# A change to a kernel

A Trainium2 kernel in raw Bass. Each change is traced through the code before it is run; then its result is given, and at the end why.

## The inputs

From the reference program:

~~~python
kernel_name = 'mk_xattn_ffn_d1_seqx_r8_c8a8ea'
~~~

The reference program's inputs, by name, type and shape:

~~~text
x: float32 [4, 256, 256]
ctx_1024: float32 [4, 256, 128]
fside_BxSx2_0: float32 [4, 256, 2]
L0_xattn_Wq: float32 [256, 256]
L0_xattn_Wkv: float32 [128, 512]
L0_xattn_Wout: float32 [256, 256]
L0_xattn_bout: float32 [256]
L0_ffn_gate_w: float32 [256, 8]
L0_ffn_up_w: float32 [256, 1024]
L0_ffn_down_w: float32 [1024, 256]
L0_ffn_expert_weight: float32 [256, 256]
L0_ffn_ln_gamma: float32 [256]
L0_ffn_ln_beta: float32 [256]
~~~

## The kernel

This version passes the check below. Parts that the changes do not touch are left out, as marked.

~~~python
import numpy as np
import concourse.bass as bass
from concourse import mybir
from contextlib import ExitStack
PE_ORDER = """
id.3@0 id.3@0 id.3@0 id.3@0 id.3@0 id.3@0 cT.0@0 id.3@1 id.3@1 id.3@1 id.3@1 id.3@1 xT.0.0@1 TR.0@2 K.0@3 id.3@4
id.3@4 id.3@4 id.3@4 xT.0.1@4 Q.0.0@5 V.0@6 Q.0.1@7 TR.1@0 id.3@1 id.3@1 cT.1@1 id.3@2 TR.2@2 xT.1.0@3 B.0.1@45
B.0.4@23 B.0.3@76 B.0.2@01 B.0.6@45 B.0.5@26 V.1@1 MT.0@0 Q.1.0@4 TR.3@6 xT.2.0@1 MT.1@0 K.1@7 id.3@3 cT.2@3 id.3@2
B.1.7@2140 B.2.8@5637 Q.2.0@4 MT.2@2 K.2@1 MT.3@7 id.3@3 xT.3.0@3 B.3.9@0645 B.4.10@2731 PV.0@4 B.5.11@6052
B.6.12@3741 id.3@2 id.3@2 id.3@2 B.7.13@2057 B.8.14@1634 MT.4@7 Q.3.0@2 MT.5@7 PV.1@3 PV.2@1 B.9.15@6027 PV.3@4
B.10.16@3526 MT.6@1 o.0@7 id.3@0 id.3@0 B.11.17@0463 B.12.18@5217 id.3@6 MT.7@6 aT.0@0 PV.4@4 B.14.20@7530 W.0@6
MT.8@1 B.13.19@2405 PV.5@3 B.15.21@7614 B.16.22@0235 MT.9@1 PV.6@7 B.17.23@3014 PV.7@2 B.18.24@5640 B.19.25@3721
x2T.0@0 o.1@5 MT.10@6 PV.8@2 B.20.26@7460 MT.11@1 E.0@3 aT.1@5 B.21.27@0721 PV.9@6 B.22.28@4532 MT.12@7 W.1@1 id.3@6
B.23.29@6247 B.24.30@3015 MT.13@4 PV.10@2 B.25.31@5067 PV.11@3 B.26.32@1426 id.3@5 V.2@5 MT.14@3 x2T.1@7
B.28.34@0241 PV.12@6 B.27.33@3712 up0.0@0 MT.15@6 B.29.35@5231 PV.13@4 B.30.36@7603 MT.16@5 cT.3@1 E.1@4 o.2@0
B.31.37@7635 up1.0@2 MT.17@1 B.32.38@3760 PV.14@4 B.34.40@5120 B.33.39@7634 MT.18@2 PV.15@1 B.35.41@7324
B.36.42@6501 K.3@4 aT.2@7 o.3@3 V.3@2 MT.19@5 B.37.43@0674 up2.0@1 MT.20@5 up3.0@4 W.2@2 B.39.45@3517 B.38.44@6402
PV.16@7 PV.17@4 PV.18@2 B.40.46@6053 B.41.47@7214 aT.3@5 dna.0@6 MT.21@0 PV.19@3 B.42.48@4752 W.3@0 dnb.0 o.4@5
dna.1@7 MT.22@3 B.44.50@1042 PV.20@6 B.43.49@5341 MT.23@2 dnb.1 aT.4@6 MT.24@1 B.46.52@5342 B.45.51@0761 W.4@2
x2T.2@6 PV.21@7 B.47.53@3425 B.48.54@0167 MT.25@5 E.2@4 x2T.3@0 B.49.55@7521 PV.22@3 B.50.56@6027 MT.26@5 E.3@1
x2T.4@4 B.51.57@3026 PV.23@5 PV.24@2 B.52.58@0374 B.53.59@5612 MT.27@7 up0.1@3 MT.28@6 B.54.60@1745 PV.25@0
B.55.61@2634 up2.1@5 MT.29@4 B.56.62@6732 PV.26@1 B.57.63@4536 up1.1@2 MT.30@1 up3.1@3 o.5@4 PV.27@0 B.58.64@6257
B.60.0@34 B.59.0@01 dna.2@7 MT.31@2 aT.5@5 dnb.2 W.5@1 B.64.0@25 B.61.0@06 B.63.0@47 B.62.0@31 dna.3@5 x2T.5@2 E.4@4
o.6@7 PV.29@3 PV.30@1 PV.28@6 PV.31@0 aT.6@7 dnb.3 E.5@3 W.6@1 o.7@2 up1.2@7 aT.7@0 up3.2@6 up0.2@1 W.7@2 up2.2@0
dna.4@7 dna.5@4 x2T.6@6 dnb.4 x2T.7@1 E.6@2 up0.3@5 up2.3@0 up1.3@6 dnb.5 E.7@7 up3.3@1 dna.7@5 dna.6@3 dnb.6 dnb.7
"""
DVE_ORDER = """
bn1.0.0 bn1.0.1 ang nm1.0.0 nm1.0.1 bn1.1.0 dK.k.0 pad.k.0 dQ.q.0.0 pad.q.0.0 lo.k.0 bn1.2.0 bn1.3.0 dQ.q.0.1 rd.0.2
rd.0.3 rd.1.0 rd.1.3 rd.0.1 rd.0.0 rd.2.0 rd.2.3 rd.1.2 rd.1.1 rd.2.2 dQ.q.1.0 rd.2.1 dK.k.1 rd.3.2 rd.3.1 rd.3.0
rd.3.3 dQ.q.2.0 dK.k.2 rd.4.2 rd.4.3 rd.4.0 rd.4.1 rd.5.3 rd.5.2 rd.5.1 rd.5.0 rd.6.3 pad.q.2.0 rd.6.0 pad.k.2
dQ.q.3.0 rd.6.1 rd.6.2 rd.7.2 rd.7.3 rd.7.1 rd.7.0 do.0 rd.8.2 rd.8.1 rd.8.3 rd.8.0 rd.9.1 rd.9.0 dW.0 bn2.0 rd.9.2
rd.9.3 rd.10.2 rd.10.0 rd.10.3 rd.10.1 rd.11.3 nm2.0 rd.11.2 rd.11.1 rd.12.2 rd.11.0 rd.12.3 do.1 rd.12.1 rd.12.0
dE.0 rd.13.2 rd.13.3 rd.13.1 rd.13.0 dW.1 rd.14.2 rd.14.1 rd.14.3 rd.14.0 rd.15.2 bn2.1 rd.15.3 rd.15.0 nm2.1
rd.15.1 rd.16.1 rd.16.3 rd.16.2 rd.16.0 rd.17.2 rd.17.3 rd.17.0 rd.17.1 dE.1 rd.18.2 do.2 rd.18.3 rd.18.1 rd.18.0
rd.19.0 rd.19.2 rd.19.3 rd.19.1 rd.20.3 rd.20.2 rd.20.0 dK.k.3 rd.20.1 rd.21.3 do.3 pad.k.3 sq1.0 rd.21.2 dW.2
rd.22.3 rd.21.1 bn2.2 rd.21.0 nm2.2 rd.22.2 rd.22.0 rd.22.1 rd.23.3 sq3.0 rd.23.0 rd.23.2 dW.3 rd.23.1 bn2.3 dy.0
do.4 nm2.3 rd.24.0 rd.24.1 rd.24.3 rd.24.2 dy.1 rd.25.1 rd.25.2 rd.25.0 dW.4 rd.25.3 bn2.4 rd.26.3 rd.26.1 rd.26.2
rd.26.0 rd.27.2 dE.2 rd.27.3 nm2.4 rd.27.0 dE.3 rd.28.2 rd.27.1 rd.28.3 bn3.0 rd.28.0 rd.29.2 rd.28.1 rd.29.3 bn3.1
rd.29.0 rd.29.1 yg.1 rd.30.3 rd.30.2 yg.0 rd.30.0 rd.30.1 rd.31.2 rd.31.3 do.5 sq3.1 rd.31.1 rd.31.0 fin.0 dy.2
bn3.2 dW.5 bn2.5 nm2.5 fin.1 do.6 dW.6 dE.5 dE.4 do.7 bn2.6 nm2.6 dW.7 dy.3 bn3.3 yg.2 fin.2 sq3.2 bn2.7 sq2.2 nm2.7
dy.4 yg.3 dE.6 fin.3 dy.5 sq0.3 dE.7 bn3.4 sq3.3 sq2.3 bn3.5 yg.5 yg.4 fin.5 fin.4 dy.6 bn3.6 yg.6 dy.7 bn3.7 fin.6
yg.7 fin.7
"""
ACT_ORDER = """
ldx.0.0 ldpos probe ldwq ldx.3.0 stackk.0 acT.0 sin.0 wpermk axT.0.0 aTR.0 wpermq sin.1 axT.0.1 sc.k.0.6 hi.k.0
sc.q.0.0.7 sc.k.0.1 aTR.2 axT.1.0 aV.0 aTR.1 acT.1 hi.q.0.1 sc.q.0.1.3 ldc.2 sc.k.0.0 exptab aV.1 aMT.0 sc.q.0.1.4
axT.2.0 aMT.1 sc.q.0.1.0 aTR.3 acT.2 ex.0.0 ex.0.1 ldvec.0 hi.q.1.0 hi.k.1 ex.0.3 ex.0.2 aMT.2 aMT.3 axT.3.0 ex.1.1
ex.1.0 ex.1.2 ex.1.3 aPV.0 sc.q.1.0.4 ex.2.1 ex.2.3 ex.2.0 ex.2.2 ex.3.0 sc.k.1.5 aMT.4 ex.3.2 ex.3.3 ex.3.1
sc.k.1.4 hi.q.2.0 aMT.5 aPV.1 lddown.2 ldexpert.0 ex.4.0 aPV.2 ex.4.1 aPV.3 ex.4.2 ex.4.3 aMT.6 ex.5.0 ex.5.1 ex.5.2
aaT.0 aMT.7 hi.k.2 ex.5.3 aPV.4 ex.6.3 ex.6.2 sc.q.2.0.3 aMT.8 ex.6.1 ex.6.0 aPV.5 ex.7.0 ex.7.2 aMT.9 ex.7.3 ex.7.1
ex.8.1 ex.8.0 aPV.6 aPV.7 ex.8.2 ex.8.3 ex.9.1 aMT.10 ax2.0 ex.9.0 ex.9.2 aPV.8 aMT.11 ex.9.3 aaT.1 aE.0 ex.10.1
ldvec.1 sc.k.2.3 aPV.9 ex.10.2 aMT.12 ex.10.0 ex.10.3 ex.11.1 ex.11.3 ex.11.0 ex.11.2 aMT.13 aPV.10 hi.q.3.0 ex.12.0
aPV.11 ex.12.1 ex.12.3 ex.12.2 aMT.14 ax2.1 ex.13.3 ex.13.2 aPV.12 aV.2 ex.13.0 sc.q.3.0.4 ex.13.1 aMT.15 aup0.0
ex.14.0 aPV.13 ex.14.2 ex.14.3 aMT.16 ex.14.1 acT.3 ex.15.0 ex.15.1 aE.1 aMT.17 aup1.0 ex.15.3 ex.15.2 aPV.14
ex.16.3 ex.16.0 aMT.18 ex.16.1 ex.16.2 aPV.15 ex.17.0 ex.17.1 ex.17.3 ex.17.2 aaT.2 aMT.19 sc.q.3.0.1 aV.3 aMT.20
aup2.0 hi.k.3 ex.18.1 aup3.0 ex.18.0 ex.18.3 ex.18.2 sc.k.3.2 ex.19.1 ex.19.0 aPV.16 aPV.18 aPV.17 ex.19.2 ex.19.3
sc.k.3.5 ex.20.0 aaT.3 ex.20.1 aMT.21 ex.20.3 aPV.19 sc.q.3.0.0 ex.20.2 aMT.22 ex.21.2 aPV.20 ex.21.0 ex.21.1 aMT.23
ex.21.3 aaT.4 aMT.24 ex.22.1 ex.22.3 ex.22.2 ex.22.0 ax2.2 aPV.21 ex.23.1 ex.23.2 aMT.25 ex.23.3 ex.23.0 ax2.3
ex.24.0 ex.24.1 aE.2 aPV.22 ex.24.3 ex.24.2 aMT.26 ex.25.1 ex.25.0 ax2.4 aPV.23 aE.3 aPV.24 ex.25.3 ex.26.1 aMT.27
ex.26.0 ex.25.2 aMT.28 aup0.1 ex.27.1 ex.26.3 ex.27.0 ex.26.2 aMT.29 aup2.1 ex.27.2 aPV.26 ex.28.0 aPV.25 aup1.1
# ... lines 61 to 64 left out
POOL_ORDER = """
ident stackq.0 stackk.1 rs1.0.0 rs1.0.1 rs1.1.0 vconst.1 vconst.0 nm1.1.0 rs1.2.0 rs1.3.0 pad.q.0.1 lo.q.0.1 nm1.2.0
stackq.1 nm1.3.0 pad.q.1.0 pad.k.1 lo.k.1 lo.q.1.0 xb.0 stackq.3 mh.4 stackq.2 xb.2 mh.5 mh.6 mh.7 xb.3 mh.8 lo.k.2
rs2.0 mh.9 lo.q.2.0 mh.10 pad.q.3.0 mh.11 mh.12 mh.13 mh.14 rs2.1 mh.15 lo.q.3.0 xb.1 x2b.0 mh.16 mh.17 mh.18 sq0.0
mh.19 mh.20 lo.k.3 rs2.2 sq2.0 mh.21 rs2.3 mh.22 x2b.3 x2b.1 mh.23 mh.24 mh.25 mh.26 rs2.4 mh.27 mh.28 x2b.2 mh.29
sq0.1 mh.30 rs3.0 sq1.1 rs3.1 sq2.1 mh.31 rs2.5 x2b.4 rs3.2 rs2.6 x2b.5 sq1.2 sq0.2 rs3.3 rs2.7 x2b.6 sq1.3 rs3.4
rs3.5 x2b.7 rs3.6 rs3.7
"""
SP_ORDER = """
# ... lines 74 to 80 left out
def items(text):
    return [tuple(int(w) if w.isdigit() else w for w in item.partition("@")[0].split(".")) for item in text.split()]
def banks_of(text):
    return [[int(d) for d in item.partition("@")[2]] for item in text.split()]
def xattn_ffn_kernel(nc, x, ctx_in, pos, Wq, Wkv, Wout, bout, gate_w, up_w, down_w, expert_w,
                     gamma, beta, out):
    f32, f32r = mybir.dt.float32, mybir.dt.float32r
    ALU, ACT, AX = mybir.AluOpType, mybir.ActivationFunctionType, mybir.AxisListType
    P = 128
    B, N, D = x.shape
    CD = ctx_in.shape[2]
    HD = 8
    T = N // P
    U = B * T
    KC = D // P
    F = up_w.shape[1]
    FT = F // P
    E = gate_w.shape[1]
    HG = 4
    NM = 4
    G = 2 * NM
    Q = P // HG
    EPS = 1e-5
    SCALE = float(1.0 / np.sqrt(np.float32(HD)))
    FREQ1 = float(np.float32(10000.0) ** np.float32(-0.5))
    NBANK = 8
    MROW = 14
    PLAIN = 4
    MAGIC = 1.5 * 2.0 ** 23
    NPROBS, NNEG = 4, 3
    NUP = 4
    pe_order, dve_order, act_order, pool_order, sp_order = (
        items(text) for text in (PE_ORDER, DVE_ORDER, ACT_ORDER, POOL_ORDER, SP_ORDER))
    def burst_units(e):
        units = []
        if e[1]:
            k = e[1] - 1
            units += [("ST", k // 2, 2 * (k % 2) + r) for r in range(2)]
        if e[2]:
            k = e[2] - 1
            units += [("S", k // 2, 2 * ((k + 1) % 2) + r) for r in range(2)]
        return units
    def units_of(e):
        if e[0] == "B":
            return burst_units(e)
        return [] if e[0] == "dnb" else [("dn",) + e[1:]] if e[0] == "dna" else [e]
    BANK, TURN, FILLER, used = {}, {}, [], [0] * NBANK
    for e, banks in zip(pe_order, banks_of(PE_ORDER)):
        if e[0] == "id":
            FILLER.append((banks[0], used[banks[0]]))
            continue
        for unit, bank_no in zip(units_of(e), banks, strict=True):
            BANK[unit], TURN[unit] = bank_no, used[bank_no]
            used[bank_no] += 1
    S_NO = {u[1:]: k for k, u in enumerate(u for u in BANK if u[0] == "S")}
    ST_NO = {u[1:]: k for k, u in enumerate(u for u in BANK if u[0] == "ST")}
    LAST_RD = {e[1]: ("S",) + e[1:] for e in dve_order if e[0] == "rd"}
    LAST_EX = {e[1]: ("ST",) + e[1:] for e in act_order if e[0] == "ex"}
    FULL = {}
    for e in pe_order:
        if e[0] not in ("B", "dna", "id"):
            FULL[("dn",) + e[1:] if e[0] == "dnb" else e] = len(FULL) + 1
    tokens_of = lambda b: [(0, P), (P, N)] if b == 0 else [(0, N)]
    JOBS = {"k": [("k", b) for b in range(B)],
            "q": [("q", b, p) for b in range(B) for p in range(len(tokens_of(b)))]}
    def job(e):
        return e[1:]
    def parts_of(j):
        return 2 if j == ("q", 0, 0) else 6
    def jobs_before(e):
        return [j for j in JOBS[e[1]] if j[1] == e[2] - 1]
    NTH, counted = {}, {}
    for e in dve_order + act_order + pool_order:
        NTH[e] = counted.setdefault(e[0], 0) + 1
        counted[e[0]] += 1
    def tiles_of(e):
        if e[0] in ("rs2", "rs3"):
            return e[1], e[1] + 1
        b, p = e[1], e[2]
        return (p, p + 1) if b == 0 else (T * b, T * (b + 1))
    BN_AT = {}
    for k, e in enumerate(dve_order):
        if e[0] in ("bn1", "bn2", "bn3"):
            for u in range(*tiles_of(e)) if e[0] == "bn1" else (e[1],):
                BN_AT[int(e[0][2]) - 1, u] = (k, u)
    def cols(e):
        return slice(*tokens_of(e[2])[e[3]]) if e[1] == "q" else slice(0, N)
    with ExitStack() as stack:
        def sb(name, shape, dt=f32):
            return stack.enter_context(nc.sbuf_tensor(name, shape, dt))
        def bank(name):
            return stack.enter_context(nc.psum_tensor(name, [P, 512], f32))
        def sem(name):
            return stack.enter_context(nc.semaphore(name))
# ... lines 175 to 181 left out
        wout = sb("wout", [P, KC, D])
        up = sb("up", [P, KC, F])
        expert = sb("expert", [P, KC, D + E])
        down = sb("down", [P, FT, D])
        bout_sb = sb("bout_sb", [P, D])
        gamma_sb = sb("gamma_sb", [P, D])
        beta_sb = sb("beta_sb", [P, D])
        ident = sb("ident", [P, P])
        neg_half = sb("neg_half", [P, T])
        consts = sb("consts", [P, 5])
        table_probe = sb("table_probe", [P, 1])
        A = 4 * U
        ang, turns, wrap = (sb(n, [P, A]) for n in ("ang", "turns", "wrap"))
        arg = sb("arg", [P, U, 2, HG, 4])
        trig = sb("trig", [P, U, 2, P])
        ones = sb("ones", [P, 1])
        table = sb("table", [P, B, 2, N])
        stats, mv = sb("stats", [P, 3, U, 6]), sb("mv", [P, 3, U, 2])
        var_eps, rstd = sb("var_eps", [P, 3, U]), sb("rstd", [P, 3, U])
        xn = sb("xn", [P, T, D])
        xnT = sb("xnT", [P, KC, N])
        cT = sb("cT", [P, N])
        by_cos, by_sin, rotated = ({w: sb(f"{n}_{w}", [P, 2, N]) for w in "kq"} for n in ("by_cos", "by_sin", "rotated"))
        hi = {w: sb(f"hi_{w}", [P, 2, N], f32r) for w in "kq"}
        lo = {w: sb(f"lo_{w}", [P, 2, N], f32r) for w in "kq"}
        kstack = [sb(f"kstack{i}", [P, G, N], f32r) for i in range(2)]
        qstack = [sb(f"qstack{i}", [P, G, N], f32r) for i in range(B)]
        vaug = [sb(f"vaug{i}", [P, T, NM * HG, 6 * HD]) for i in range(2)]
        mneg = [sb(f"mneg{i}", [P, HG, 2]) for i in range(NNEG)]
        mnat = [sb(f"mnat{i}", [P, HG, 2, 2]) for i in range(2)]
        mT = [sb(f"mT{i}", [2 * HG * 2, P], f32r) for i in range(2)]
        mT_plain = [sb(f"mT_plain{i}", [HG * 2, P]) for i in range(2)]
        probs = [sb(f"probs{i}", [P, HG, 2, T, P]) for i in range(NPROBS)]
        oT = [sb(f"oT{i}", [P, NM, P]) for i in range(2)]
        rden = sb("rden", [P, 2, 4 * HD])
        attn = [sb(f"attn{i}", [P, D]) for i in range(2)]
        attnT = [sb(f"attnT{i}", [P, KC, P]) for i in range(2)]
# ... lines 219 to 221 left out
        route = sb("route", [P, U])
        moe = [sb(f"moe{i}", [P, D]) for i in range(2)]
        whole = [sb(f"whole{i}", [P, 2, T * P]) for i in range(2)]
        inner = trig[:].rearrange("p u s r -> p (u s r)").rearrange("p (f n) -> p f n", f=FT)
        y = [sb(f"y{i}", [P, D]) for i in range(2)]
        ps = [bank(f"ps{i}") for i in range(NBANK)]
        ld_x = {(b, p): sem(f"ld_x{b}{p}") for b in range(B) for p in range(len(tokens_of(b)))}
        ld_c = [sem(f"ld_c{b}") for b in range(B)]
        ld_pos, ld_wq, ld_wkv = (sem(s) for s in ("ld_pos", "ld_wq", "ld_wkv"))
        ld_vec = [sem(f"ld_{n}") for n in ("bout", "gamma", "beta")]
        ld_up, ld_wout, ld_expert, ld_down = (sem(s) for s in ("ld_up", "ld_wout", "ld_expert", "ld_down"))
        ident_ready, ones_ready = sem("ident_ready"), sem("ones_ready")
        k_const = [sem(f"k_const{i}") for i in range(2)]
        q_const = [sem(f"q_const{i}") for i in range(B)]
        v_const = [sem(f"v_const{i}") for i in range(2)]
        arg_ready, trig_ready = sem("arg_ready"), sem("trig_ready")
        wk_ready, wq_ready = sem("wk_ready"), sem("wq_ready")
        mv_ready = [sem(f"mv_ready{i}") for i in range(3)]
        rstd_ready = [sem(f"rstd_ready{i}") for i in range(3)]
        xn_ready, x2n_ready = sem("xn_ready"), sem("x2n_ready")
        bg_full = sem("bg_full")
        bank_free = [sem(f"bank_free{i}") for i in range(NBANK)]
        rotated_ready, hi_ready, lo_ready = (
            {j: sem(n + "_" + "".join(map(str, j))) for w in "kq" for j in JOBS[w]}
            for n in ("rotated_ready", "hi_ready", "lo_ready"))
        k_sent = [sem(f"k_sent{b}") for b in range(B)]
        k_plain = sem("k_plain")
        q_sent = {(b, p): sem(f"q_sent{b}{p}") for b in range(B) for p in range(len(tokens_of(b)))}
        s_full, st_full, mnat_ready = sem("s_full"), sem("st_full"), sem("mnat_ready")
        m_sent = [sem(f"m_sent{i}") for i in range(2)]
        xb_ready, x2b_ready, route_ready = sem("xb_ready"), sem("x2b_ready"), sem("route_ready")
        square_ready = [sem(f"square_ready{g}") for g in range(NUP)]
        gained_ready, fin_ready = sem("gained_ready"), sem("fin_ready")
        out_done = sem("out_done")
        dve_chain, pool_chain = sem("dve_chain"), sem("pool_chain")
        def bg(e):
            return ps[BANK[e]]
        def filled(eng, e):
            eng.wait_ge(bg_full, FULL[e])
        def emptied(ins, e):
            return ins.then_inc(bank_free[BANK[e]], 1)
        def taken(eng, e):
            eng.wait_ge(bank_free[BANK[e]], TURN[e] + 1)
        def strip(i):
            return slice(Q * i, Q * (i + 1))
        def place(M):
            return M // (T * NM), M // NM % T, M % NM
        def tile(t):
            return slice(t * P, (t + 1) * P)
        def x_n(w, n):
            return w[:, 0:2 * n].rearrange("p (x n) -> p x n", x=2)
        def sent_before(eng, w, b):
            if b >= 1 and w == "k":
                eng.wait_ge(k_sent[b - 1], 96)
            elif b >= 1:
                for p in range(len(tokens_of(b - 1))):
                    eng.wait_ge(q_sent[b - 1, p], 16 * parts_of(("q", b - 1, p)))
        def turn_pairs(eng, e):
            w, b, n = e[1], e[2], cols(e)
            taken(eng, ("K", b) if w == "k" else ("Q", b, e[3]))
            if b == 1:
                eng.wait_ge(k_plain if w == "k" else q_sent[0, 0], 32)
            for before in jobs_before(e):
                if parts_of(before) == 6:
                    eng.wait_ge(lo_ready[before], 1)
            r, c, d = rotated[w], by_cos[w], by_sin[w]
            ins = eng.tensor_tensor(r[:, 0, n], c[:, 0, n], d[:, 1, n], ALU.subtract)
            ins = eng.tensor_tensor(r[:, 1, n], c[:, 1, n], d[:, 0, n], ALU.add)
            ins.then_inc(rotated_ready[job(e)], 1)
        def low_part(eng, e):
            w, b, n = e[1], e[2], cols(e)
            eng.wait_ge(hi_ready[job(e)], 1)
            sent_before(eng, w, b)
            eng.tensor_tensor(lo[w][:, :, n], rotated[w][:, :, n], hi[w][:, :, n].bitcast(f32), ALU.subtract)\
                .then_inc(lo_ready[job(e)], 1)
        def to_stack(eng, e, waited):
            w, b, c = e[1], e[2], e[-1]
            n = cols(e)
            if c >= 6:
                to, const, sent = (kstack[1], k_const[1], k_plain) if w == "k" else (qstack[0], q_const[0], q_sent[0, 0])
                if (e[1:-1], "plain") not in waited:
                    waited.add((e[1:-1], "plain"))
                    eng.wait_ge(rotated_ready[job(e[:-1])], 1)
                    eng.wait_ge(const, 1)
                eng.dma_start(to[c % 2::8, :, n].bitcast(f32), rotated[w][:, c % 2, n]).then_inc(sent, 16)
                return
            high = c < 4
            stacks, const = (kstack, k_const) if w == "k" else (qstack, q_const)
            at = b % len(stacks)
            copy = (0, 1, 2)[c // 2] if w == "k" else (0, 2, 1)[c // 2]
            half = c % 2
            if (e[1:-1], high) not in waited:
                waited.add((e[1:-1], high))
                eng.wait_ge((hi_ready if high else lo_ready)[job(e[:-1])], 1)
                eng.wait_ge(const[at], 1)
                if w == "k" and b >= 1:
                    last = PLAIN if b == 1 else T * NM * (b - 1)
                    eng.wait_ge(st_full, max(ST_NO[M, i] for M in range(last) for i in range(HG)) + 1)
# ... lines 320 to 322 left out
        def square(eng, e):
            g, v = int(e[0][2]), e[1]
            taken(eng, (f"up{g}", v))
            if v == 0:
                for b in range(B):
                    filled(eng, ("TR", b))
            else:
                for t in range(T):
                    filled(eng, ("dn", T * (v - 1) + t))
            h = whole[g % 2][:]
            eng.tensor_tensor(inner[:, 2 * g:2 * g + 2, :], h, h, ALU.mult).then_inc(square_ready[g], 1)
        def order_wk(eng, copy):
            eng.wait_ge(ld_wkv, 16)
            for half in range(2):
                to = wk_rows[:, half, :].rearrange("p (i a g) -> p i a g", i=HG, a=4)
                of = wkv[:, 0:D].rearrange("p (i g a x) -> p i a g x", i=HG, g=G, a=4)[..., half]
                copy(to, of).then_inc(wk_ready, 1)
        def order_wq(eng, copy):
            eng.wait_ge(ld_wq, 16)
            for k in range(KC):
                for half in range(2):
                    to = wq_rows[:, k, half, :].rearrange("p (i a g) -> p i a g", i=HG, a=4)
                    of = wq[:, k, :].rearrange("p (i g a x) -> p i a g x", i=HG, g=G, a=4)[..., half]
                    copy(to, of).then_inc(wq_ready, 1)
        def norm_on_dve(dve, to, source, i, u):
            return dve.scalar_tensor_tensor(out=to, in0=source, scalar=mv[:, i, u, 0:1],
                                            in1=rstd[:, i, u:u + 1].broadcast_to((P, D)),
                                            op0=ALU.subtract, op1=ALU.mult)
        def norm(eng, to, source, i, u):
            return eng.tensor_scalar(to, source, mv[:, i, u, 0:1], rstd[:, i, u:u + 1], ALU.subtract, ALU.mult)
        block = stack.enter_context(nc.Block())
# ... lines 354 to 356 left out
        def load(eng, e):
# ... lines 358 to 376 left out
            elif what == "ldexpert":
                to, of = ((expert[:, :, 0:D], expert_w), (expert[:, :, D:D + E], gate_w))[e[1]]
                eng.dma_start(to, by_rows(of)).then_inc(ld_expert, 16)
            elif what == "ldup":
                k = e[1]
                eng.dma_start(up[:, k, :], up_w[k * P:(k + 1) * P, :]).then_inc(ld_up, 16)
            elif what == "lddown":
                f = slice(2 * e[1], 2 * e[1] + 2)
                eng.dma_start(down[:, f, :], by_rows(down_w)[:, f, :]).then_inc(ld_down, 16)
            elif what == "ldvec":
                v, to = ((bout, bout_sb), (gamma, gamma_sb), (beta, beta_sb))[e[1]]
                eng.dma_start(to[:], v.rearrange("(a d) -> a d", a=1).broadcast_to((P, D))).then_inc(ld_vec[e[1]], 16)
        @block.sync
        def _(sp):
            waited = set()
            for e in sp_order:
# ... lines 393 to 397 left out
                elif what == "sM":
                    M = e[1]
# ... lines 400 to 403 left out
                    else:
                        to, of = qstack[b][MROW::Q // 2], mT[M % 2][:].bitcast(f32)
                    sp.dma_start(to[:, 2 * m:2 * m + 2, tile(t)].bitcast(f32), of).then_inc(m_sent[M % 2], 16)
                elif what == "out":
                    u = e[1]
                    sp.wait_ge(fin_ready, NTH["fin", u])
                    sp.dma_start(out[u // T].rearrange("(p t) d -> p t d", t=T)[:, u % T, :], x_sb[:, u, :])\
                        .then_inc(out_done, 16)
            sp.wait_ge(out_done, 16 * U)
        @block.gpsimd
        def _(pool):
            chain = [0]
            def link(ins):
                chain[0] += 1
                ins.then_inc(pool_chain, 1)
                pool.wait_ge(pool_chain, chain[0])
            for e in pool_order:
                what = e[0]
# ... lines 422 to 436 left out
                elif what in ("rs1", "rs2", "rs3"):
                    i = int(what[2]) - 1
                    a, z = tiles_of(e)
                    pool.wait_ge(mv_ready[i], sum(1 for v in range(U) if BN_AT[i, v] <= BN_AT[i, z - 1]))
                    link(pool.tensor_scalar(var_eps[:, i, a:z], mv[:, i, a:z, 1], EPS, None, ALU.add))
                    pool.tensor_tensor(rstd[:, i, a:z], var_eps[:, i, a:z], neg_half[:, 0:z - a], ALU.pow)\
# ... lines 443 to 466 left out
                elif what == "mh":
                    M = e[1]
# ... lines 469 to 473 left out
                    link(pool.tensor_scalar(high.bitcast(f32r), of, 1.0, 0.0, ALU.mult, ALU.add))
                    pool.tensor_tensor(low.bitcast(f32r), of, high, ALU.subtract).then_inc(mnat_ready, 1)
                elif what == "x2b":
                    u = e[1]
                    pool.wait_ge(ld_vec[2], 16)
                    pool.wait_ge(x2n_ready, NTH["nm2", u])
                    pool.tensor_tensor(x_sb[:, u, :], x_sb[:, u, :], beta_sb[:], ALU.add).then_inc(x2b_ready, 1)
                elif what in ("sq0", "sq1", "sq2", "sq3"):
                    square(pool, e)
        @block.scalar
        def _(act):
            waited, probs_free = set(), set()
            def copy(e, to, of):
                filled(act, e)
                emptied(act.activation(to, of, ACT.Copy), e)
            for e in act_order:
# ... lines 490 to 547 left out
                elif what == "aMT":
                    M = e[1]
# ... lines 550 to 563 left out
                elif what == "aPV":
                    M = e[1]
# ... lines 566 to 582 left out
                    copy(("x2T", u), x2nT[v % 2][:, :, tile(u % T)], bg(("x2T", u))[:, 0:D].rearrange("p (k n) -> p k n", k=KC))
                elif what == "aE":
                    u = e[1]
                    act.wait_ge(route_ready, NTH["dE", u])
                    if u >= 2:
                        taken(act, ("dn", u - 2))
# ... lines 589 to 599 left out
        def _(dve):
            chain, split = [0], set()
            def link(ins):
                chain[0] += 1
                ins.then_inc(dve_chain, 1)
                dve.wait_ge(dve_chain, chain[0])
            def mean_variance(source, i, u):
                link(dve.bn_stats(stats[:, i, u, :], source))
                dve.bn_aggr(mv[:, i, u, :], stats[:, i, u, :]).then_inc(mv_ready[i], 1)
            def angles():
                a = ang[:]
# ... lines 611 to 633 left out
                ins = dve.scalar_tensor_tensor(out=wrap[:], in0=a, scalar=-1.0, in1=a, op0=ALU.mult, op1=ALU.max)
                ins.then_inc(dve_chain, 1)
                chain[0] += 1
                dve.tensor_tensor(arg[:, :, 0, :, :], by_strip(a), by_strip(a), ALU.max)
                dve.wait_ge(dve_chain, chain[0])
                dve.tensor_tensor(arg[:, :, 1, :, :], by_const(4), by_strip(wrap[:]), ALU.subtract).then_inc(arg_ready, 1)
            for e in dve_order:
# ... lines 641 to 658 left out
                elif what in ("dK", "dQ"):
# ... lines 660 to 669 left out
                    dve.tensor_tensor(c[:, :, n], bank_, by(0), ALU.mult)
                    emptied(dve.tensor_tensor(d[:, :, n], bank_, by(1), ALU.mult), src)
                elif what == "pad":
                    turn_pairs(dve, e)
                elif what == "lo":
                    low_part(dve, e)
                elif what == "rd":
                    M, i = e[1], e[2]
                    k = S_NO[M, i]
                    dve.wait_ge(s_full, k + 1)
                    if M >= NNEG and M not in split:
                        split.add(M)
                        if M - NNEG < PLAIN:
                            filled(dve, ("MT", M - NNEG))
                        else:
                            dve.wait_ge(mnat_ready, NTH["mh", M - NNEG])
                    emptied(dve.tensor_reduce(mneg[M % NNEG][:, i, :],
                                              bg(("S", M, i))[:].rearrange("p (s k) -> p s k", s=2),
                                              AX.X, ALU.max, negate=True), ("S", M, i))
                elif what == "do":
                    u = e[1]
                    filled(dve, ("o", u))
                    if u >= 2:
                        filled(dve, ("aT", u - 2))
                    o = bg(("o", u))[:].rearrange("p (h r) -> p h r", r=2 * HD)
                    link(dve.reciprocal(rden[:, u % 2, :], o[:, :, HD]))
                    emptied(dve.tensor_tensor(attn[u % 2][:].rearrange("p (h d) -> p h d", d=HD), o[:, :, 0:HD],
                                              rden[:, u % 2, :].unsqueeze(2).broadcast_to((P, 4 * HD, HD)), ALU.mult),
                            ("o", u))
                elif what == "dW":
                    u = e[1]
                    filled(dve, ("W", u))
                    dve.wait_ge(xb_ready, NTH["xb", u // T])
                    emptied(dve.tensor_tensor(x_sb[:, u, :], bg(("W", u))[:, 0:D], x_sb[:, u, :], ALU.add), ("W", u))
                elif what == "bn2":
                    u = e[1]
                    taken(dve, ("W", u))
                    mean_variance(x_sb[:, u, :], 1, u)
                elif what == "nm2":
                    u = e[1]
                    dve.wait_ge(rstd_ready[1], NTH["rs2", u])
                    if u >= 2:
                        filled(dve, ("x2T", u - 2))
                    norm_on_dve(dve, x2n[u % 2][:], x_sb[:, u, :], 1, u).then_inc(x2n_ready, 1)
                elif what == "dE":
                    u = e[1]
                    filled(dve, ("E", u))
                    link(dve.max(top8[:, u, :], bg(("E", u))[:, D:D + E]))
                    dve.tensor_tensor(route[:, u:u + 1], top8[:, u, 0:1], top8[:, u, 1:2], ALU.add)\
                        .then_inc(route_ready, 1)
                elif what in ("sq0", "sq1", "sq2", "sq3"):
                    square(dve, e)
                elif what == "dy":
                    u = e[1]
                    filled(dve, ("dn", u))
                    taken(dve, ("E", u))
                    if u >= 2:
                        dve.wait_ge(fin_ready, NTH["fin", u - 2])
                    emptied(dve.tensor_tensor(y[u % 2][:], bg(("dn", u))[:, 0:D], moe[u % 2][:], ALU.add), ("dn", u))
                elif what == "bn3":
                    u = e[1]
                    taken(dve, ("dn", u))
                    mean_variance(y[u % 2][:], 2, u)
                elif what == "yg":
                    u = e[1]
                    dve.wait_ge(ld_vec[1], 16)
                    dve.wait_ge(mv_ready[2], NTH["bn3", u])
                    dve.scalar_tensor_tensor(out=y[u % 2][:], in0=y[u % 2][:], scalar=mv[:, 2, u, 0:1], in1=gamma_sb[:],
                                             op0=ALU.subtract, op1=ALU.mult).then_inc(gained_ready, 1)
                elif what == "fin":
                    u = e[1]
                    dve.wait_ge(gained_ready, NTH["yg", u])
                    dve.wait_ge(rstd_ready[2], NTH["rs3", u])
                    dve.wait_ge(x2b_ready, NTH["x2b", u])
                    dve.scalar_tensor_tensor(out=x_sb[:, u, :], in0=y[u % 2][:], scalar=rstd[:, 2, u:u + 1],
                                             in1=x_sb[:, u, :], op0=ALU.mult, op1=ALU.add).then_inc(fin_ready, 1)
        @block.tensor
        def _(pe):
            met = {}
            def once(signal, value):
                if met.get(signal.name, 0) < value:
                    met[signal.name] = value
                    pe.wait_ge(signal, value)
            def read_out(e):
                once(bank_free[BANK[e]], TURN[e] + 1)
            def begin(e):
                if TURN[e]:
                    once(bank_free[BANK[e]], TURN[e])
            def transposes(e, blocks):
                begin(e)
                at = 0
                for block_, rows in blocks:
                    ins = pe.transpose(bg(e)[0:rows, at:at + P], block_, ident[:])
                    at += P
                ins.then_inc(bg_full, 1)
            def product(to, lhs, rhs):
                for k in range(len(lhs)):
                    ins = pe.matmul(to, lhs[k], rhs[k], start=(k == 0), stop=(k == len(lhs) - 1))
                return ins
            def plain_wait(M, i):
                b, t, _ = place(M)
                if M < PLAIN:
                    once(k_plain, 32)
                    once(q_sent[0, 0], 32)
                else:
                    once(k_sent[b], 96)
                    once(q_sent[b, t if b == 0 else 0], 96)
                begin(("S", M, i))
            def rows_of(M, i, s):
                b, t, m = place(M)
                q = qstack[b][strip(i), 2 * m + s, tile(t)]
                if M < PLAIN:
                    return q.bitcast(f32), kstack[1][strip(i), 2 * m + s, :].bitcast(f32)
                return q, kstack[b % 2][strip(i), 2 * m + s, :]
            def plain(M, i, s):
                q, k = rows_of(M, i, s)
                return pe.matmul(bg(("S", M, i))[:, s * N:(s + 1) * N], q, k, start=(s == 0), stop=(s == 1))
            def transposed_wait(M, i):
                once(m_sent[M % 2], 16 * (M // 2 + 1))
                begin(("ST", M, i))
            def transposed(M, i, s, k):
                at = (s * T + k) * P
                queries, keys = rows_of(M, i, s)
                return pe.matmul(bg(("ST", M, i))[:, at:at + P], keys[:, tile(k)], queries,
                                 start=(s == 0 and k == 0), stop=(s == 1 and k == 1))
            fillers = 0
            once(ident_ready, 1)
            for e in pe_order:
# ... lines 798 to 829 left out
                elif what == "K":
# ... lines 831 to 834 left out
                    for half in range(2):
                        ins = product(bg(e)[:, half * N:(half + 1) * N], [wk_rows[:, half, :]], [cT[:]])
                    ins.then_inc(bg_full, 1)
                elif what == "V":
                    b = e[1]
# ... lines 840 to 842 left out
                    for t in range(T):
                        ins = product(bg(e)[:, t * D:(t + 1) * D], [cT[:, tile(t)]], [wkv[:, D:2 * D]])
                    ins.then_inc(bg_full, 1)
                elif what == "xT":
                    b, p = e[1], e[2]
                    once(xn_ready, NTH["nm1", b, p] if b == 0 else b + 2)
                    transposes(e, [(xn[:, t, tile(k)], P) for k in range(KC) for t in ((p,) if b == 0 else range(T))])
                elif what == "Q":
# ... lines 851 to 856 left out
                    for half in range(2):
                        ins = product(bg(e)[:, half * w:(half + 1) * w], [wq_rows[:, k, half, :] for k in range(KC)],
                                      [xnT[:, k, n] for k in range(KC)])
                    ins.then_inc(bg_full, 1)
                elif what == "MT":
                    M = e[1]
# ... lines 863 to 868 left out
                elif what == "PV":
                    M = e[1]
                    b, t, m = place(M)
                    read_out(LAST_EX[M])
                    read_out(("V", b))
                    begin(e)
                    for s in range(2):
                        for k in range(T):
                            for i in range(HG):
                                ins = pe.matmul(bg(e)[strip(i), 0:P], vaug[b % 2][:, k, NM * i + m, 2 * HD * s:2 * HD * s + Q],
                                                probs[M % NPROBS][:, i, s, k, :],
                                                start=(s == 0 and k == 0), stop=(s == 1 and k == T - 1))
                    ins.then_inc(bg_full, 1)
                elif what == "o":
                    u = e[1]
# ... lines 884 to 886 left out
                elif what == "aT":
                    u = e[1]
                    read_out(("o", u))
                    transposes(e, [(attn[u % 2][:, tile(k)], P) for k in range(KC)])
                elif what == "W":
                    u = e[1]
                    read_out(("aT", u))
                    once(ld_wout, 16 * NM)
                    begin(e)
                    product(bg(e)[:, 0:D], [attnT[u % 2][:, k, :] for k in range(KC)], [wout[:, k, :] for k in range(KC)])\
                        .then_inc(bg_full, 1)
                elif what == "x2T":
                    u = e[1]
                    once(x2n_ready, NTH["nm2", u])
                    transposes(e, [(x2n[u % 2][:, tile(k)], P) for k in range(KC)])
                elif what == "E":
                    u = e[1]
                    read_out(("x2T", u))
                    once(ld_expert, 32)
                    begin(e)
                    product(bg(e)[:, 0:D + E], [x2nT[u // T % 2][:, k, tile(u % T)] for k in range(KC)],
                            [expert[:, k, :] for k in range(KC)]).then_inc(bg_full, 1)
                elif what in ("up0", "up1", "up2", "up3"):
                    g, v = int(what[2]), e[1]
                    for t in range(T):
                        read_out(("x2T", T * v + t))
                    once(ld_up, 16 * KC)
                    begin(e)
                    for f in range(2):
                        ins = product(bg(e)[:, f * N:(f + 1) * N], [up[:, k, tile(2 * g + f)] for k in range(KC)],
                                      [x2nT[v % 2][:, k, :] for k in range(KC)])
                    ins.then_inc(bg_full, 1)
                elif what in ("dna", "dnb"):
                    u = e[1]
                    groups = (0, 1) if what == "dna" else (2, 3)
                    for g in groups:
                        once(square_ready[g], u // T + 1)
                    if what == "dna":
                        once(ld_down, 64)
                        begin(("dn", u))
                    for f in range(2 * groups[0], 2 * groups[-1] + 2):
                        ins = pe.matmul(bg(("dn", u))[:, 0:D], inner[:, f, tile(u % T)], down[:, f, :],
                                        start=(f == 0), stop=(f == FT - 1))
                    if what == "dnb":
                        ins.then_inc(bg_full, 1)
_INS = ["x", "ctx_1024", "fside_BxSx2_0", "L0_xattn_Wq", "L0_xattn_Wkv", "L0_xattn_Wout", "L0_xattn_bout",
        "L0_ffn_gate_w", "L0_ffn_up_w", "L0_ffn_down_w", "L0_ffn_expert_weight", "L0_ffn_ln_gamma",
        "L0_ffn_ln_beta"]
def kernel(**inputs):
    import numpy as _np
    import concourse.bacc as _bacc
    from concourse import mybir as _mybir
    from concourse.bass_utils import run_bass_kernel_spmd as _run
    nc = _bacc.Bacc("TRN2", target_bir_lowering=False, num_devices=1)
    arrays, args = {}, []
    for name in _INS:
        a = _np.ascontiguousarray(inputs[name])
        arrays[f"in_{name}"] = a
        args.append(nc.dram_tensor(f"in_{name}", a.shape, _mybir.dt.from_np(a.dtype), kind="ExternalInput").ap())
    result = nc.dram_tensor("result", inputs["x"].shape, _mybir.dt.float32, kind="ExternalOutput").ap()
    xattn_ffn_kernel(nc, *args, result)
    r = _run(nc, [arrays], core_ids=[0])
    return r.results[0]["result"]
~~~

## The check

Each version is built for the chip and then run in the instruction-level simulator with its race detector on. The run must end, and the outputs must be finite and agree with the reference within bounds. A version can fail by a data race, a semaphore race, a deadlock, NaN or inf, wrong values, a read of memory that it has not written, or a refusal by the build. The simulator fills memory that was never written with NaN and refuses most reads of bytes that still belong to an earlier tile.

## Change 1, to the kernel above

~~~diff
--- before.py
+++ after.py
@@ -38,8 +38,8 @@
 rd.26.0 rd.27.2 dE.2 rd.27.3 nm2.4 rd.27.0 dE.3 rd.28.2 rd.27.1 rd.28.3 bn3.0 rd.28.0 rd.29.2 rd.28.1 rd.29.3 bn3.1
 rd.29.0 rd.29.1 yg.1 rd.30.3 rd.30.2 yg.0 rd.30.0 rd.30.1 rd.31.2 rd.31.3 do.5 sq3.1 rd.31.1 rd.31.0 fin.0 dy.2
 bn3.2 dW.5 bn2.5 nm2.5 fin.1 do.6 dW.6 dE.5 dE.4 do.7 bn2.6 nm2.6 dW.7 dy.3 bn3.3 yg.2 fin.2 sq3.2 bn2.7 sq2.2 nm2.7
-dy.4 yg.3 dE.6 fin.3 dy.5 sq0.3 dE.7 bn3.4 sq3.3 sq2.3 bn3.5 yg.5 yg.4 fin.5 fin.4 dy.6 bn3.6 yg.6 dy.7 bn3.7 fin.6
-yg.7 fin.7
+dy.4 yg.3 dE.6 fin.3 dy.5 sq0.3 dE.7 bn3.4 sq3.3 sq2.3 bn3.5 yg.5 yg.4 fin.5 fin.4 dy.6 bn3.6 yg.6 dy.7 bn3.7 yg.7
+fin.6 fin.7
 """
 ACT_ORDER = """
 ldx.0.0 ldpos probe ldwq ldx.3.0 stackk.0 acT.0 sin.0 wpermk axT.0.0 aTR.0 wpermq sin.1 axT.0.1 sc.k.0.6 hi.k.0
@@ -197,6 +197,7 @@
         ones = sb("ones", [P, 1])
         table = sb("table", [P, B, 2, N])
         stats, mv = sb("stats", [P, 3, U, 6]), sb("mv", [P, 3, U, 2])
+        part_stats = sb("part_stats", [P, 2, 6])
         var_eps, rstd = sb("var_eps", [P, 3, U]), sb("rstd", [P, 3, U])
         xn = sb("xn", [P, T, D])
         xnT = sb("xnT", [P, KC, N])
@@ -251,6 +252,7 @@
         m_sent = [sem(f"m_sent{i}") for i in range(2)]
         xb_ready, x2b_ready, route_ready = sem("xb_ready"), sem("x2b_ready"), sem("route_ready")
         square_ready = [sem(f"square_ready{g}") for g in range(NUP)]
+        first_columns = sem("first_columns")
         gained_ready, fin_ready = sem("gained_ready"), sem("fin_ready")
         out_done = sem("out_done")
         dve_chain, pool_chain = sem("dve_chain"), sem("pool_chain")
@@ -262,6 +264,8 @@
             return ins.then_inc(bank_free[BANK[e]], 1)
         def taken(eng, e):
             eng.wait_ge(bank_free[BANK[e]], TURN[e] + 1)
+        def column_parts(u):
+            return [slice(0, D)] if u < U - 1 else [slice(0, D // 2), slice(D // 2, D)]
         def strip(i):
             return slice(Q * i, Q * (i + 1))
         def place(M):
@@ -721,15 +725,29 @@
                     square(dve, e)
                 elif what == "dy":
                     u = e[1]
-                    filled(dve, ("dn", u))
                     taken(dve, ("E", u))
                     if u >= 2:
                         dve.wait_ge(fin_ready, NTH["fin", u - 2])
-                    emptied(dve.tensor_tensor(y[u % 2][:], bg(("dn", u))[:, 0:D], moe[u % 2][:], ALU.add), ("dn", u))
+                    for c in column_parts(u):
+                        if c.stop < D:
+                            dve.wait_ge(first_columns, 1)
+                        else:
+                            filled(dve, ("dn", u))
+                        ins = dve.tensor_tensor(y[u % 2][:, c], bg(("dn", u))[:, c], moe[u % 2][:, c], ALU.add)
+                        if c.stop < D:
+                            ins.then_inc(dve_chain, 1)
+                            chain[0] += 1
+                            dve.wait_ge(dve_chain, chain[0])
+                            dve.bn_stats(part_stats[:, 0, :], y[u % 2][:, c])
+                    emptied(ins, ("dn", u))
                 elif what == "bn3":
                     u = e[1]
                     taken(dve, ("dn", u))
-                    mean_variance(y[u % 2][:], 2, u)
+                    if len(column_parts(u)) == 1:
+                        mean_variance(y[u % 2][:], 2, u)
+                    else:
+                        link(dve.bn_stats(part_stats[:, 1, :], y[u % 2][:, column_parts(u)[1]]))
+                        dve.bn_aggr(mv[:, 2, u, :], part_stats[:].rearrange("p n s -> p (n s)")).then_inc(mv_ready[2], 1)
                 elif what == "yg":
                     u = e[1]
                     dve.wait_ge(ld_vec[1], 16)
@@ -924,11 +942,12 @@
                     if what == "dna":
                         once(ld_down, 64)
                         begin(("dn", u))
-                    for f in range(2 * groups[0], 2 * groups[-1] + 2):
-                        ins = pe.matmul(bg(("dn", u))[:, 0:D], inner[:, f, tile(u % T)], down[:, f, :],
-                                        start=(f == 0), stop=(f == FT - 1))
-                    if what == "dnb":
-                        ins.then_inc(bg_full, 1)
+                    for c in column_parts(u):
+                        for f in range(2 * groups[0], 2 * groups[-1] + 2):
+                            ins = pe.matmul(bg(("dn", u))[:, c], inner[:, f, tile(u % T)], down[:, f, c],
+                                            start=(f == 0 and c.start == 0), stop=(f == FT - 1 and c.stop == D))
+                        if what == "dnb":
+                            ins.then_inc(bg_full if c.stop == D else first_columns, 1)
 _INS = ["x", "ctx_1024", "fside_BxSx2_0", "L0_xattn_Wq", "L0_xattn_Wkv", "L0_xattn_Wout", "L0_xattn_bout",
         "L0_ffn_gate_w", "L0_ffn_up_w", "L0_ffn_down_w", "L0_ffn_expert_weight", "L0_ffn_ln_gamma",
         "L0_ffn_ln_beta"]
~~~

### Trace

1. The diff, hunk by hunk.
   - `DVE_ORDER`: `yg.7` moves ahead of `fin.6`. This touches `y`, `mv`, `gained_ready` and `fin_ready`.
   - `part_stats`: a new SBUF tensor `[P, 2, 6]` in fp32, 48 bytes per partition.
   - `first_columns`: a new semaphore.
   - `column_parts(u)`: one slice `0:D` for u < 7, and two halves for u = 7.
   - `dy`: one add per part. The first half waits on `first_columns`, increments `dve_chain`, and is followed by `bn_stats` into `part_stats[:, 0, :]`.
   - `bn3`: for u = 7, `bn_stats` on the second half, then `bn_aggr` over both groups.
   - PE `dna`/`dnb`: matmuls looped over column parts, with changed start and stop flags and an increment of `first_columns`.

2. Sizes. `xT` for b ≥ 1 packs KC·T blocks of 128 columns in a 512-column bank. The order strings reach u = 7 and b = 3. With T = 2 this gives B = 4, U = 8, N = 256, KC = 2 and D = 256. F is 8 tiles, since `inner` takes slices `2g:2g+2` for g = 0..3. For u = 7 the parts are 0:128 and 128:256. The 48 added bytes are small. The printed semaphores number around a hundred, so one more stays under the 256 on the core, of which some are reserved.

3. Order change. Does `yg.7` ahead of `fin.6` spoil anything? `yg.7` works on `y[1]` and `fin.6` reads `y[0]`. The `yg` sequence is 1, 0, 2, 3, 5, 4, 6, 7, so `NTH["yg", 6]` = 7 and `NTH["yg", 7]` = 8. The `fin` sequence is unchanged, so the SP waits keep their numbers. `yg.7` waits on `mv_ready[2]` for `bn3.7`, which stands just before it. `fin.6` waits on `rs3.6`, which depends on `bn3.6`, already ahead. No cycle appears.

4. PE for an ordinary tile, u = 3. `column_parts(3)` is `[slice(0, 256)]`. `dna` runs f = 0..3 with start at f = 0. `dnb` runs f = 4..7 with stop at f = 7, then increments `bg_full`. That matches the old instructions. `c.stop == D` holds, so `first_columns` is untouched. `dy.3` waits `taken E` and then `filled`. Swapping these two waits is harmless, because `E.3` and `aE.3` do not depend on `dy.3`.

5. PE for u = 7, flags. `dna.7@5` gives bank 5. `dna` issues part 0 with f = 0 (start), 1, 2, 3, then part 1 with f = 0..3 and no start. Does part 1 accumulate onto stale data? The Trainium skill's PSUM page says a `first_mm` matmul clears the written bits of the whole 2 KiB bank on the quadrants it writes. The output covers 128 partitions, so columns 128:256 are clear and part 1's f = 0 overwrites. Its f = 1..3 add. In between, `dna.6` and `dnb.6` use bank 3, so bank 5 keeps its bits. `dnb.7` adds f = 4..7 to part 0, then f = 4..7 to part 1. Values come out right. Part 0 never gets a stop flag, which has no effect on the hardware by the same page.

6. Increments for u = 7. In `dnb.7`, part 0's f = 7 matmul increments `first_columns` to 1. PE then issues four more matmuls, f = 4, 5, 6, 7, into `bg(("dn", 7))[:, 128:256]`. Only the last increments `bg_full`. `first_columns` has one increment and one waiter with value 1, so no semaphore ambiguity arises.

7. DVE for u = 7, first part. The waits are `taken(dve, ("E", 7))`, `fin_ready` for `fin.5`, and `first_columns` at 1. The add then reads `bg(("dn", 7))[:, 0:128]`. Which PE instructions must be complete by then? Only those up to part 0's f = 7. What orders the four following matmuls against this read? `E.7` stands before `dnb.7` in `PE_ORDER`, and `fin.5` comes from DVE itself, so neither wait covers them. `filled(dve, ("dn", 7))` comes only in the second loop trip, after the read. In the other direction PE waits for nothing between part 0 and part 1: `once(square_ready[g], 4)` stands before the loops, and no `bank_free` wait is in between.

8. Do the two accesses share memory in the sense that counts? Byte ranges are disjoint: bytes 0..511 against 512..1023 of each partition. Both lie in bank 5, since `ps[5]` is one `[P, 512]` fp32 bank, and both cover all four quadrants. The Trainium skill's PSUM page states that a TensorE write and a VectorE read on the same bank and quadrant at once raise `PSUM_COLLISION`, disjoint columns included, with wrong data for the reader. The guard must therefore be by bank and quadrant.

9. Could ordering by time rescue it? DVE has `dy.6 bn3.6 yg.6` ahead of `dy.7`, which may delay the read. That is timing, with no semaphore behind it. A detector judging by ordering sees PE part 1 and the DVE read as unordered in either case.

10. DVE chain in `dy.7`. The first add writes `y[1][:, 0:128]`, increments `dve_chain`, and DVE waits on the new total before `bn_stats` reads it. The following add writes `y[1][:, 128:256]`, which is disjoint from that read. `ins` is then the second add, so `emptied` increments `bank_free[5]` once, keeping the count. `y[1]`'s previous tile, u = 5, is done by the `fin.5` wait.

11. `bn3.7`. `taken(dve, ("dn", 7))` waits for the second add, so `bn_stats` on 128:256 reads finished data. `link` waits for that `bn_stats` before `bn_aggr`. The earlier `bn_stats` into group 0 precedes the second add, whose completion was awaited; the DVE queue is strict FIFO, so that wait covers it. Both groups are written before the read, and 12 values from two equal halves aggregate to the same mean and variance. `mv_ready[2]` still gets one increment.

12. Operand checks. The add has one PSUM input and one SBUF input, legal for VectorE. `down[:, f, c]` and the 128-column outputs are legal for matmul. `moe[1]` is covered by the `E.7` wait, because its `bank_free` increment comes with `aE.7`, whose body is partly left out.

13. Weighing. Arithmetic, counts, deadlock and buffer reuse all close. What remains is the DVE read of bank 5's first half, unordered with four PE matmuls into bank 5's second half. It is absent from the earlier version, where `filled` preceded the only read. The forecast is a PSUM bank conflict reported by the race detector. The residual doubt is whether the detector judges only by bytes or by actual overlap in time.

Verdict before the run: it fails with a data race (chance of passing: 14 in 100).

### Result

The version failed with a data race.

~~~text
PsumBankConflict: PSUM bank conflict (core 0): DVE READ(ps5) and the earlier PE WRITE(ps5) both use PSUM bank 5, partitions 0-31, and nothing orders them: the earlier instruction is PE instruction #1707 and engine DVE is only synchronized with PE instructions through #1703.
Prior Instruction I-4274 :  PE Matmult out=[dt.float32@ps5_set+128:[[512, 128], [1, 128]]] in=[dt.float32@down_set+1920:[[2048, 128], [1, 128]], dt.float32@trig_set+1920:[[2048, 128], [1, 128]]] start_tensor_calc=False stop_tensor_calc=True tile_size=(128, 128) tile_position=(0, 0)  update:S[bg_full]++1
Current Instruction I-2031 : DVE TensorTensor wait:S[first_columns]>=1 out=[dt.float32@y1_set:[[256, 128], [1, 128]]] in=[dt.float32@ps5_set:[[512, 128], [1, 128]], dt.float32@moe1_set:[[256, 128], [1, 128]]] op=AluOpType.add  update:S[dve_chain]++1
~~~

## Trying a fix

Steps 7 and 8 found it: PE #1707 writes ps5 from column 128, while the DVE add reading ps5 is synchronized through #1703 by `first_columns`. Giving the second half its own bank preserves the overlap; bank 6 qualifies, its last unit `up1.3` being finished before `dna.7`.

~~~diff
--- before.py
+++ after.py
@@ -23,5 +23,5 @@
 B.60.0@34 B.59.0@01 dna.2@7 MT.31@2 aT.5@5 dnb.2 W.5@1 B.64.0@25 B.61.0@06 B.63.0@47 B.62.0@31 dna.3@5 x2T.5@2 E.4@4
 o.6@7 PV.29@3 PV.30@1 PV.28@6 PV.31@0 aT.6@7 dnb.3 E.5@3 W.6@1 o.7@2 up1.2@7 aT.7@0 up3.2@6 up0.2@1 W.7@2 up2.2@0
-dna.4@7 dna.5@4 x2T.6@6 dnb.4 x2T.7@1 E.6@2 up0.3@5 up2.3@0 up1.3@6 dnb.5 E.7@7 up3.3@1 dna.7@5 dna.6@3 dnb.6 dnb.7
+dna.4@7 dna.5@4 x2T.6@6 dnb.4 x2T.7@1 E.6@2 up0.3@5 up2.3@0 up1.3@6 dnb.5 E.7@7 up3.3@1 dna.7@56 dna.6@3 dnb.6 dnb.7
 """
 DVE_ORDER = """
@@ -124,4 +124,6 @@
         if e[0] == "B":
             return burst_units(e)
+        if e == ("dna", U - 1):
+            return [("dn", U - 1), ("dnh", U - 1)]
         return [] if e[0] == "dnb" else [("dn",) + e[1:]] if e[0] == "dna" else [e]
     BANK, TURN, FILLER, used = {}, {}, [], [0] * NBANK
@@ -267,4 +269,6 @@
         def column_parts(u):
             return [slice(0, D)] if u < U - 1 else [slice(0, D // 2), slice(D // 2, D)]
+        def part_unit(u, c):
+            return ("dnh" if c.start else "dn", u)
         def strip(i):
             return slice(Q * i, Q * (i + 1))
@@ -734,14 +738,12 @@
                         else:
                             filled(dve, ("dn", u))
-                        ins = dve.tensor_tensor(y[u % 2][:, c], bg(("dn", u))[:, c], moe[u % 2][:, c], ALU.add)
+                        part = part_unit(u, c)
+                        emptied(dve.tensor_tensor(y[u % 2][:, c], bg(part)[:, c], moe[u % 2][:, c], ALU.add), part)
                         if c.stop < D:
-                            ins.then_inc(dve_chain, 1)
-                            chain[0] += 1
-                            dve.wait_ge(dve_chain, chain[0])
+                            taken(dve, part)
                             dve.bn_stats(part_stats[:, 0, :], y[u % 2][:, c])
-                    emptied(ins, ("dn", u))
                 elif what == "bn3":
                     u = e[1]
-                    taken(dve, ("dn", u))
+                    taken(dve, part_unit(u, column_parts(u)[-1]))
                     if len(column_parts(u)) == 1:
                         mean_variance(y[u % 2][:], 2, u)
@@ -942,9 +944,10 @@
                     if what == "dna":
                         once(ld_down, 64)
-                        begin(("dn", u))
+                        for c in column_parts(u):
+                            begin(part_unit(u, c))
                     for c in column_parts(u):
                         for f in range(2 * groups[0], 2 * groups[-1] + 2):
-                            ins = pe.matmul(bg(("dn", u))[:, c], inner[:, f, tile(u % T)], down[:, f, c],
-                                            start=(f == 0 and c.start == 0), stop=(f == FT - 1 and c.stop == D))
+                            ins = pe.matmul(bg(part_unit(u, c))[:, c], inner[:, f, tile(u % T)], down[:, f, c],
+                                            start=(f == 0), stop=(f == FT - 1))
                         if what == "dnb":
                             ins.then_inc(bg_full if c.stop == D else first_columns, 1)
~~~

The first add reads bank 5 after its last matmul, while later matmuls write bank 6. Each bank has its own start, stop, `begin` and `bank_free` increment, and no later unit uses bank 6, so existing turns stay. `bn3.7` waits for the second add. Remaining risks are left-out code that walks the units and the two-group `bn_aggr`; both look small. Chance of passing: 88 in 100.

The patched version passed the check.

The run confirms that the patched version, with the second half in bank 6, passes the detector and gives values within bounds; it was not run on a chip. The patch cures the fault: both column parts and the early `bn_stats` remain, and no overlap is given up. Its cost is a second bank for tile 7. Only u = 7 is split, so the printed code shows no other place to mend. The `yg.7` move was not tested alone.

## Why change 1 failed

The deciding rule is that a TensorE write and a VectorE read need an order between them wherever they share a PSUM bank and quadrant, even at disjoint columns. It stands on the Trainium skill's PSUM page, and the detector applies it. Before the change, `filled(dve, ("dn", u))` preceded the only read and covered every matmul of the tile.

On a chip, the same page reports an error and wrong read data when such accesses overlap. A chip is therefore exposed to harm; this kernel was not run on one.

The trace in hindsight. Steps 7 and 8 decided it and hold. The first result settles step 9's question and step 13's doubt: the detector objects to unordered use of a bank, not only to shared bytes.

Recounted and holding: the `yg` order with its counts 7 and 8, eight F tiles, D = 256, and the two column halves.

Step 12 rests on the partly left-out body of `aE` for `moe`, and so does step 4's claim that `aE.3` does not depend on `dy.3`. Step 5's use of the cleared written bits was not reached as a fault by the failing run. The patched version no longer needs it, because each half starts in its own bank. Its pass also bears out step 11: the two-group `bn_aggr` gives values within bounds.

To carry over. When a matmul group is split so that another engine can read the first columns early, check which matmuls still write that PSUM bank after the early signal. Disjoint columns of one bank × quadrant do not separate a TensorE write from a VectorE read.
